# A change to a kernel

A Trainium2 kernel in raw Bass. Each change is traced through the code before it is run; then its result is given, and at the end why.

## The inputs

From the reference program:

~~~python
kernel_name = 'mk_xattn_seq_d4_seqx_r8_04a61a'
~~~

The reference program's inputs, by name, type and shape:

~~~text
x: float32 [16, 128, 256]
ctx_2048: float32 [16, 128, 256]
mask_Bx1x2048_bf1: bool [16, 1, 256]
mask_1x1xSxS2_fc1: float32 [1, 1, 128, 128]
mask_Bx1xSxS2_ff1: float32 [16, 1, 128, 128]
L0_xattn_ln1_scale: float32 [256]
L0_xattn_ln1_offset: float32 [256]
L0_xattn_wq1: float32 [256, 2048]
L0_xattn_bq1: float32 [2048]
L0_xattn_wk1: float32 [256, 2048]
L0_xattn_bk1: float32 [2048]
L0_xattn_wv1: float32 [256, 2048]
L0_xattn_bv1: float32 [2048]
L0_xattn_wo1: float32 [2048, 256]
L0_xattn_bo1: float32 [256]
L0_xattn_bias_k1: float32 [1, 1, 16, 128]
L0_xattn_bias_v1: float32 [1, 1, 16, 128]
L0_xattn_ln2_scale: float32 [256]
L0_xattn_ln2_offset: float32 [256]
L0_xattn_wq2: float32 [256, 2048]
L0_xattn_bq2: float32 [2048]
L0_xattn_wk2: float32 [256, 2048]
L0_xattn_bk2: float32 [2048]
L0_xattn_wv2: float32 [256, 2048]
L0_xattn_bv2: float32 [2048]
L0_xattn_wo2: float32 [2048, 256]
L0_xattn_bo2: float32 [256]
L0_xattn_bias_k2: float32 [1, 1, 16, 128]
L0_xattn_bias_v2: float32 [1, 1, 16, 128]
L0_xattn_ln_mlp_scale: float32 [256]
L0_xattn_ln_mlp_offset: float32 [256]
L0_xattn_w_fc1: float32 [256, 1024]
L0_xattn_b_fc1: float32 [1024]
L0_xattn_w_fc2: float32 [1024, 256]
L0_xattn_b_fc2: float32 [256]
L1_xattn_Wq: float32 [128, 128]
L1_xattn_bq: float32 [128]
L1_xattn_Wk: float32 [128, 128]
L1_xattn_bk: float32 [128]
L1_xattn_Wv: float32 [128, 128]
L1_xattn_bv: float32 [128]
L2_xattn_ln1_s: float32 [256]
L2_xattn_ln1_b: float32 [256]
L2_xattn_w_qkv: float32 [256, 768]
L2_xattn_b_qkv: float32 [768]
L2_xattn_w_ao: float32 [256, 256]
L2_xattn_b_ao: float32 [256]
L2_xattn_ln2_s: float32 [256]
L2_xattn_ln2_b: float32 [256]
L2_xattn_w_q: float32 [256, 256]
L2_xattn_b_q: float32 [256]
L2_xattn_w_kv: float32 [256, 512]
L2_xattn_b_kv: float32 [512]
L2_xattn_w_co: float32 [256, 256]
L2_xattn_b_co: float32 [256]
L2_xattn_ln3_s: float32 [256]
L2_xattn_ln3_b: float32 [256]
L2_xattn_w1: float32 [256, 1024]
L2_xattn_b1: float32 [1024]
L2_xattn_w2: float32 [1024, 256]
L2_xattn_b2: float32 [256]
L3_xattn_Wq: float32 [128, 128]
L3_xattn_Wk: float32 [128, 128]
L3_xattn_Wv: float32 [128, 128]
L3_xattn_Wo: float32 [128, 128]
L3_xattn_ln_q_g: float32 [128]
L3_xattn_ln_q_b: float32 [128]
L3_xattn_ln_kv_g: float32 [128]
L3_xattn_ln_kv_b: float32 [128]
L3_xattn_ffn_ln_g: float32 [128]
L3_xattn_ffn_ln_b: float32 [128]
L3_xattn_W1: float32 [128, 256]
L3_xattn_b1: float32 [256]
L3_xattn_W2: float32 [256, 128]
L3_xattn_b2: float32 [128]
~~~

## The kernel

This version passes the check below. Parts that the changes do not touch are left out, as marked.

~~~python
from contextlib import ExitStack
import numpy as np
import concourse.bass as bass
from concourse import mybir
from concourse.alu_op_type import AluOpType as ALU
F32 = mybir.dt.float32
F32R = mybir.dt.float32r
I32 = mybir.dt.int32
U8 = mybir.dt.uint8
ACT = mybir.ActivationFunctionType
X_AXIS = mybir.AxisListType.X
P = 128
B = 16
# ... lines 14 to 28 left out
ROUNDS = B // SLOTS
# ... lines 30 to 33 left out
PACK = 4
# ... lines 35 to 42 left out
class FeedForward:
    def __init__(self, sem):
        self.chain = sem("ff_chain")
        self.rows_normed = sem("ff_rows_normed")
        self.turned = sem("ff_turned")
        self.in_ready = sem("ff_in_ready")
        self.up_ready = sem("ff_up_ready")
        self.hidden_ready = sem("ff_hidden_ready")
        self.down_ready = sem("ff_down_ready")
        self.x_added = sem("ff_x_added")
class FeedForward3:
    def __init__(self, sem):
        self.chain = sem("ff3_chain")
        self.x_copied = sem("ff3_x_copied")
        self.turned = sem("ff3_turned")
# ... lines 58 to 61 left out
        self.hidden_ready = sem("ff3_hidden_ready")
        self.down_ready = sem("ff3_down_ready")
class Masked:
    def __init__(self, sem, name):
# ... lines 66 to 72 left out
        self.turned = sem(f"{name}_turned")
# ... lines 74 to 93 left out
        self.x_added = sem(f"{name}_x_added")
class Packed:
    def __init__(self, sem, name):
# ... lines 97 to 121 left out
        self.x_added = sem(f"{name}_x_added")
# ... lines 123 to 133 left out
def inverse_root(dve, chain, out, var, shifted, work):
    chain.link(dve.tensor_scalar(shifted, var, EPS, None, ALU.add))
    chain.link(dve.tensor_scalar(out.bitcast(I32), shifted.bitcast(I32), -0.5, 1597463007.0,
                                 ALU.mult, ALU.add))
    for _ in range(3):
        chain.link(dve.scalar_tensor_tensor(work, out, -0.5, out, ALU.mult, ALU.mult))
        chain.link(dve.tensor_tensor(work, work, shifted, ALU.mult))
        chain.link(dve.scalar_tensor_tensor(out, work, 1.5, out, ALU.add, ALU.mult))
def row_statistics(dve, chain, rows, stats, idle):
# ... lines 143 to 146 left out
    dve.sem_inc(idle, 1)
# ... lines 148 to 156 left out
def over_groups(engine, window):
# ... lines 158 to 160 left out
    with engine.Fori(0, PAIRS // 2 - 1) as i:
# ... lines 162 to 167 left out
def over_windows(engine, window):
    window(-1, 1, False, False, True, 0)
    window(0, 0, True, False, True, 0)
    with engine.Fori(0, B // SLOTS - 1) as i:
# ... lines 172 to 175 left out
def over_steps(engine, window):
# ... lines 177 to 179 left out
    with engine.Fori(0, B // SLOTS - 2) as i:
# ... lines 181 to 186 left out
def after(engine, sem, count):
    if not isinstance(count, int) or count > 0:
        engine.wait_ge(sem, count)
# ... lines 190 to 192 left out
def program(nc, t, out, outer):
    def sem(name):
        return outer.enter_context(nc.semaphore(name))
# ... lines 196 to 201 left out
    norm_rows = sbuf(outer, "norm_rows", [P, SLOTS, D])
# ... lines 203 to 213 left out
    b_up = sbuf(outer, "b_up", [P, 2, F0 // P])
# ... lines 215 to 309 left out
    idle = sem("idle")
# ... lines 311 to 344 left out
    x_added = sem("x_added")
    later_loaded = sem("later_loaded")
    weights2_loaded = sem("weights2_loaded")
# ... lines 348 to 362 left out
    n3.turned = sem("n3_turned")
# ... lines 364 to 386 left out
    small_loads += [(b_up[:, 0, :], column("L0_xattn_b_fc1")), (b_up[:, 1, :], column("L2_xattn_b1"))]
# ... lines 388 to 425 left out
    def _(pe):
# ... lines 427 to 441 left out
        def turn_normed(layer):
            with pe.Fori(0, ROUNDS) as i:
                r = ROUNDS * layer + i
# ... lines 445 to 450 left out
        def pairs(layer):
            pe.wait_ge(normed_low_ready, DC * ROUNDS * (layer + 1))
# ... lines 453 to 482 left out
            def window(g, k, pair, core, carry, following):
                gg = g + PAIRS * GROUPS * layer
                for b in range(GROUP):
# ... lines 486 to 501 left out
                            pe.wait_ge(probs_copied, ss - 1)
                        for h in range(2):
                            last = pe.transpose(wide_turned[:, h * P:(h + 1) * P], probs0[:, a, h, 0:P], ident[:, :])
                        last.then_inc(probs_turned, 1)
                    if following and b != 2:
                        project(gg + 1, k + 1, pair_number(layer, pair, k + 1), (0, 2, None, 5)[b])
                    if following and b == 2:
                        project(gg + 1, k + 1, pair_number(layer, pair, k + 1), 3)
                    if turns:
                        pe.wait_ge(probs_copied, ss)
                        pe.wait_ge(v_copied, 2 * gg + (b + 1) // 2)
                        if carry or layer or b >= 3:
                            pe.wait_ge(heads_split, ss - 2 + GROUP)
                        for h in range(2):
                            last = pe.matmul(wide_heads[a % 2][:, h * P:(h + 1) * P], v0[parity][:, a, h * P:(h + 1) * P],
                                             probs_t0[:, a, h, :], start=True, stop=True)
                        last.then_inc(heads_ready, 1)
                    if b >= 2 and core or b < 2 and carry:
                        a = (b - 2) % GROUP
                        slot = (k if b >= 2 else k - 1) // GROUPS % 2
                        pe.wait_ge(heads_split, ss - 1 + GROUP)
                        if a % 2 == 0 and (carry or layer):
                            pe.wait_ge(x_added, 2 * gg + b // 2 - 1 + ADD_CREDIT)
                        for h in range(2):
                            w = slice(h * D, (h + 1) * D)
                            last = product3(out_bank[:, a % 2 * D:(a % 2 + 1) * D], heads_high[:, h, a, :], heads_low[:, h, a, :],
                                            weights_high[slot][:, 3, w], weights_low[slot][:, 3, w], h == 0, h == 1)
                        if a % 2:
                            last.then_inc(out_ready, 1)
                    if following and b in (0, 2):
                        project(gg + 1, k + 1, pair_number(layer, pair, k + 1), (1, None, 4)[b])
# ... lines 533 to 547 stand in the diff
                        last = pe.matmul(bank[1 + f // 2][:, (f % 2) * D:(f % 2 + 1) * D], w_up[:, c, f * P:(f + 1) * P],
# ... lines 549 to 554 stand in the diff
                            pe.wait_ge(s.hidden_ready, F0 // P * r + f + 1)
# ... lines 556 to 561 stand in the diff
                    pe.wait_ge(s.k_low, 2 * b + j // (HN // 2) + 1)
                if j % PACK == 0:
                    pe.wait_ge(s.spread, PACKS * b + j // PACK + 1)
            if j >= 2 and core or j < 2 and carry:
                pe.wait_ge(s.exp_ready, HN * b + j - 1)
            if core:
                for unit in range(UNITS):
                    last = pe.matmul(score_bank[j % 2][:, unit * D:(unit + 1) * D], q_spread[u][:, j, unit * P:(unit + 1) * P],
                                     k_packed[u][:, j // PACK, :], start=True, stop=True)
                last.then_inc(s.scores, 1)
            if j >= 2 and core or j < 2 and carry:
                if carry or j >= 4:
                    pe.wait_ge(s.probs_copied, HN * b + j - 3)
                for c in range(UNITS):
                    for unit in range(UNITS):
                        last = pe.transpose(turn_bank[j % 2][:, (UNITS * c + unit) * P:(UNITS * c + unit + 1) * P],
                                            probs[j % 2][:, unit * D + c * P:unit * D + (c + 1) * P], ident[:, :])
                last.then_inc(s.probs_turned, 1)
            if j % PACK == 2 and (j > 2 and core or j == 2 and carry):
                g = (j - 2) // PACK - 1 if j > 2 else PACKS - 1
                v = vn[u] if j > 2 else vn[1 - u]
                if g == 0:
                    pe.wait_ge(s.v_ready, b + 1)
                pe.wait_ge(s.probs_copied, HN * b + j - 2)
                if carry or j > 6:
                    pe.wait_ge(s.sums_copied, PACKS * b + (j - 2) // PACK - 1)
                for c in range(UNITS):
                    for n in range(PACK):
                        last = pe.matmul(sum_bank[n * QUAD:(n + 1) * QUAD, 0:D], v[:, c, PACK * g + n, :],
                                         probs_t[(PACK * g + n) % 8][:, c * D:(c + 1) * D], start=c == 0, stop=c == UNITS - 1)
                last.then_inc(s.sums, 1)
# ... lines 593 to 612 left out
        def packed_sums_turned(s, b, core):
# ... lines 614 to 617 left out
            else:
                pe.wait_ge(s.x_added, b - 1)
# ... lines 620 to 623 left out
        def layer1():
# ... lines 625 to 633 left out
            def window(b, u, core, carry, following, turn):
                for j in range(HN if core or following else PACK * 2 + 2):
# ... lines 636 to 648 left out
                    if following and j == 12:
                        if carry:
                            pe.wait_ge(s.x_added, b)
# ... lines 652 to 658 left out
        def layer2(cross):
            s = n2
            pe.wait_ge(attention2_loaded, loads2_count)
            def window(b, u, core, carry, following, ahead, next_turn, ahead_turn):
                n = b + B * cross
                for j in range(STEPS):
                    g = STEPS * n + j
                    turns = j >= 2 and core or j < 2 and carry
                    if core:
# ... lines 668 to 670 left out
                        after(pe, s.masked, g - 1)
                        pe.matmul(score_bank[j % 2][:, :], qn[u][:, j // 2 * P:(j // 2 + 1) * P], km[u][:, j * BANK:(j + 1) * BANK],
                                  start=True, stop=True).then_inc(s.scores, 1)
                    if turns:
                        pe.wait_ge(s.exp_ready, g - 1)
                        after(pe, s.probs_copied, g - 2)
# ... lines 677 to 679 left out
                    if following and j == 0:
                        pe.wait_ge(s.in_ready, n + 2)
                        after(pe, s.qk_ready, n + 1)
# ... lines 683 to 694 left out
                    if carry and j == 2:
                        pe.wait_ge(s.sums_copied, STEPS * n)
                        after(pe, s.x_added, n - 1)
# ... lines 698 to 705 left out
                    if ahead and j == 3:
# ... lines 707 to 716 left out
                        last.then_inc(s.turned, 1)
                    if turns:
# ... lines 719 to 722 left out
                        after(pe, s.sums_copied, g - 3)
# ... lines 724 to 734 left out
        def layer3():
            s = n3
            pe.wait_ge(packed_ready, 2)
            def window(b, u, core, carry, following, turn):
                for j in range(HN if core or following else PACK * 2 + 2):
                    if core or carry:
                        packed_core(s, b, u, j, core, carry)
                    if following and j == 1:
# ... lines 743 to 748 left out
                        last.then_inc(s.turned, 1)
# ... lines 750 to 767 left out
                    if following and j == 12:
                        if carry:
                            pe.wait_ge(s.x_added, b)
# ... lines 771 to 777 left out
        def feed_forward3():
            s = ff3
            with pe.Fori(0, ROUNDS) as i:
                for u in range(SLOTS):
                    b = SLOTS * i + u
                    pe.wait_ge(s.x_copied, b + 1)
                    for n in range(2):
                        last = pe.transpose(bank[u][:, n * P:(n + 1) * P], placed[u][:, 0, n * P:(n + 1) * P], ident[:, :])
                    last.then_inc(s.turned, 1)
                for u in range(SLOTS):
                    b = SLOTS * i + u
                    pe.wait_ge(s.rows_normed, b + 1)
                    for n in range(2):
                        last = pe.transpose(bank[2 + u][:, n * P:(n + 1) * P], norm3[u][:, 0, n * P:(n + 1) * P], ident[:, :])
                    last.then_inc(s.turned_back, 1)
                for u in range(SLOTS):
                    b = SLOTS * i + u
                    pe.wait_ge(s.in_ready, b + 1)
                    for f in range(2):
                        last = pe.matmul(bank[4 + u][:, f * D:(f + 1) * D], w3_up[:, f * P:(f + 1) * P], ln_t3[u][:, 0, :],
                                         start=True, stop=True)
                    last.then_inc(s.up_ready, 1)
                for u in range(SLOTS):
                    b = SLOTS * i + u
                    pe.wait_ge(s.hidden_ready, 2 * (b + 1))
                    for f in range(2):
                        last = pe.matmul(bank[6 + u][:, 0:D], w3_down[:, f, :], hidden3[u][:, f, :], start=f == 0, stop=f == 1)
                    last.then_inc(s.down_ready, 1)
        turn_context()
        for layer in range(2):
            turn_normed(layer)
            pairs(layer)
        feed_forward(0, weights0_loaded)
# ... lines 811 to 817 stand in the diff
    def _(act):
        def split_context():
            for g in range(GROUPS):
                for c in range(DC):
                    act.wait_ge(rows_turned, DC * g + c + 1)
                    act.activation(ctx_high[:, c, g * TOK:(g + 1) * TOK], bank[2 * (g % 2) + c][:, :], ACT.Copy)\
                       .then_inc(ctx_high_ready, 1)
        def split_normed(layer):
            with act.Fori(0, ROUNDS) as i:
                for c in range(DC):
                    act.wait_ge(normed_ready, DC * (ROUNDS * layer + i) + c + 1)
                    act.sem_inc(idle, 1)
                    act.activation(normed_high[:, c, ds(i * SLOTS * P, SLOTS * P)], normed[:, c, :], ACT.Copy)\
                       .then_inc(normed_high_ready, 1)
        def pairs(layer):
            def copy_keys(gg, k, h):
                slot, n = k // GROUPS % 2, k % GROUPS
                keys = k0[k % 2]
                act.wait_ge(qk_ready, 4 * gg + 2 + h + 1)
                if n < 2:
                    act.activation(keys[:, h, :, P:P + 1], columns[slot][:, 2:3, h:h + 1].broadcast_to([P, GROUP, 1]), ACT.Copy)
                act.activation(keys[:, h, :, 0:P], project_bank[h][:, :].rearrange("p (b k) -> p b k", b=GROUP), ACT.Identity,
                               bias=columns[slot][:, 1, h:h + 1]).then_inc(k_copied, 1)
            def window(g, k, pair, core, carry, following):
                gg = g + PAIRS * GROUPS * layer
                for b in range(GROUP):
                    ss = GROUP * gg + b
                    turns = b > 0 and core or b == 0 and carry
                    a = (b - 1) % GROUP
                    if turns:
                        act.wait_ge(probs_turned, ss)
                        act.activation(probs_t0[:, a, :, :], wide_turned[:, 0:2 * P].rearrange("p (h q) -> p h q", h=2), ACT.Copy)\
                           .then_inc(probs_copied, 1)
                    if core:
                        act.wait_ge(max_ready, ss + 1)
                        for h in range(2):
                            last = act.activation(probs0[:, b, h, :], wide_scores[b % 2][:, h * KEYS0:(h + 1) * KEYS0], ACT.Exp,
                                                  bias=neg_max0[:, b, h:h + 1], accum_out=sums0[:, b, h:h + 1])
                        last.then_inc(exp_ready, 1)
                    if turns:
                        slot = (k if b else k - 1) // GROUPS % 2
                        act.wait_ge(heads_ready, ss)
                        for h in range(2):
                            last = act.activation(heads_high[:, h, a, :], wide_heads[a % 2][:, h * P:(h + 1) * P], ACT.Identity,
                                                  bias=columns[slot][:, 3, h:h + 1])
                        last.then_inc(heads_high_ready, 1)
                    if following and b in (1, 2):
                        copy_keys(gg + 1, k + 1, b - 1)
# ... lines 866 to 881 stand in the diff
                if j % PACK == 2 and (carry or j >= 10):
                    act.wait_ge(s.sums, PACKS * b + (j - 2) // PACK - 1)
                act.activation(probs_t[(j - 2) % 8][:, :], turn_bank[j % 2][:, :], ACT.Copy).then_inc(s.probs_copied, 1)
            if core:
                act.wait_ge(s.max_ready, HN * b + j + 1)
                for unit in range(UNITS):
                    part = slice(unit * D, (unit + 1) * D)
                    last = act.activation(probs[j % 2][:, part], score_bank[j % 2][:, part], ACT.Exp,
                                          bias=neg_max[j % 2][:, unit:unit + 1])
                last.then_inc(s.exp_ready, 1)
        def packed_high(s, b, u, j, at, q_bias, k_bias):
            n = b + 1
            for half in range(2):
                for name, projected, target, bias, ready in (("q", s.q_projected, q_packed[1 - u], q_bias, s.q_high),
                                                             ("k", s.k_projected, k_packed[1 - u], k_bias, s.k_high)):
                    if j == at[name] + half:
                        act.wait_ge(projected, 2 * n + half + 1)
                        if bias is None:
                            last = act.activation(target[:, 2 * half:2 * half + 2, :],
                                                  aux[2 * half][:, :].rearrange("p (g d) -> p g d", g=2), ACT.Copy)
                        else:
                            for k in range(2):
                                g = 2 * half + k
                                last = act.activation(target[:, g, :], aux[2 * half][:, k * D:(k + 1) * D], ACT.Identity,
                                                      bias=bias[:, g:g + 1])
                        last.then_inc(ready, 1)
        def layer1():
            s = n1
            act.wait_ge(packed_ready, 1)
            def window(b, u, core, carry, following, turn):
                for j in range(HN if core or following else PACK * 2 + 2):
# ... lines 913 to 917 left out
            act.wait_ge(s.x_added, B)
            act.activation(std_t[:, :, :], std_t[:, :, :], ACT.Sqrt).then_inc(std_ready, 1)
        def layer2(cross):
            s = n2
            norm = 3 + cross
            def window(b, u, core, carry, following, ahead, next_turn, ahead_turn):
                n = b + B * cross
                for j in range(STEPS):
                    g = STEPS * n + j
                    turns = j >= 2 and core or j < 2 and carry
                    if following and j == 1:
                        act.wait_ge(s.projected, n + 2)
                        for c in range(DC):
                            act.activation(qn[1 - u][:, c * P:(c + 1) * P], aux[1][:, c * P:(c + 1) * P], ACT.Identity,
                                           bias=b_q2[:, cross, c:c + 1], scale=SCALE2)
                        for c in range(DC):
                            last = act.activation(kn[1 - u][:, c * P:(c + 1) * P], aux[1][:, (DC + c) * P:(DC + c + 1) * P],
                                                  ACT.Identity, bias=b_qk2[:, cross, 1, c:c + 1])
                        last.then_inc(s.qk_ready, 1)
                    if turns:
                        act.wait_ge(s.probs_turned, g - 1)
                        after(act, s.sums, g - 3)
# ... lines 940 to 943 left out
                    if j >= 1 and core or j == 0 and carry:
                        act.wait_ge(s.max_ready, g)
                        k = (j - 1) % 2
                        for h in range(PACK):
                            part = slice(h * P, (h + 1) * P)
                            last = act.activation(probs[k][:, part], scores_masked[k][:, part], ACT.Exp, bias=neg_max[k][:, h:h + 1])
# ... lines 950 to 953 left out
                    if ahead and j == 3:
                        act.wait_ge(s.turned, n + 3)
                        for c in range(DC):
                            last = act.activation(rows_t[u][:, c, :], aux[0][:, c * P:(c + 1) * P], ACT.Identity,
                                                  bias=norm_offset[:, norm, c:c + 1], scale=norm_scale[:, norm, c:c + 1])
# ... lines 959 to 962 left out
        def layer3():
            s = n3
            def window(b, u, core, carry, following, turn):
                for j in range(HN if core or following else PACK * 2 + 2):
                    if core or carry:
                        packed_core(s, b, u, j, core, carry)
                    if following and j == 6:
                        act.wait_ge(s.turned_back, b + 2)
                        act.sem_inc(idle, 1)
                        act.activation(x[:, ds(b + 1, 1), :].rearrange("p a d -> p (a d)"), aux[0][:, 0:D], ACT.Identity,
                                       bias=ln3[:, 1:2], scale=ln3[:, 0:1])
                        act.activation(keys_in[:, :], aux[0][:, D:2 * D], ACT.Identity,
                                       bias=ln3[:, 3:4], scale=ln3[:, 2:3]).then_inc(s.in_ready, 1)
                    if carry and j == 8:
                        act.wait_ge(s.heads_turned, b)
                        act.activation(heads_t[0][:, :], aux[1][:, 0:D], ACT.Copy).then_inc(s.heads_copied, 1)
                    if following:
                        packed_high(s, b, u, j, dict(q=8, k=11), None, None)
            over_windows(act, window)
        def feed_forward3():
            s = ff3
            with act.Fori(0, ROUNDS) as i:
                for u in range(SLOTS):
                    act.wait_ge(s.turned_back, SLOTS * i + u + 1)
                    act.activation(ln_t3[u][:, 0, :], bank[2 + u][:, 0:D], ACT.Identity, bias=ln3[:, 5:6], scale=ln3[:, 4:5])\
                       .then_inc(s.in_ready, 1)
                for u in range(SLOTS):
                    act.wait_ge(s.up_ready, SLOTS * i + u + 1)
                    for f in range(2):
                        act.activation(hidden3[u][:, f, :], bank[4 + u][:, f * D:(f + 1) * D], ACT.Gelu, bias=b3_up[:, f:f + 1])\
                           .then_inc(s.hidden_ready, 1)
        split_context()
        for layer in range(2):
            split_normed(layer)
            pairs(layer)
        feed_forward(0, 2, ACT.Gelu)
# ... lines 999 to 1005 stand in the diff
    def _(dve):
        def spread_over(tile, shape, axis):
            return tile.unsqueeze(axis).broadcast_to(shape)
        def split_context():
            for g in range(GROUPS):
                tok = slice(g * TOK, (g + 1) * TOK)
                for c in range(DC):
                    dve.wait_ge(ctx_high_ready, DC * g + c + 1)
                    dve.tensor_tensor(ctx_low[:, c, tok], bank[2 * (g % 2) + c][:, :], ctx_high[:, c, tok].bitcast(F32),
                                      ALU.subtract).then_inc(ctx_low_ready, 1)
        def norm_two(chain, i, sem_ready):
            for u in range(SLOTS):
                chain.mark(dve.bn_stats(stats.sums[:, u, :], x[:, ds(SLOTS * i + u, 1), :].rearrange("p a d -> p (a d)")))
            chain.join()
            dve.sem_inc(idle, 1)
            for u in range(SLOTS):
                chain.mark(dve.bn_aggr(stats.mean_var[:, u, :], stats.sums[:, u, :]))
            chain.join()
            inverse_root(dve, chain, stats.rstd[:, 0:SLOTS], stats.mean_var[:, 0:SLOTS, 1], stats.shifted[:, 0:SLOTS],
                         stats.work[:, 0:SLOTS])
            for u in range(SLOTS):
                dve.tensor_scalar(norm_rows[:, u, :], x[:, ds(SLOTS * i + u, 1), :].rearrange("p a d -> p (a d)"),
                                  stats.mean_var[:, u, 0:1], stats.rstd[:, u:u + 1], ALU.subtract, ALU.mult)\
                   .then_inc(sem_ready, 1)
        NORM_TWO = 2 * SLOTS + 11
        def add_row_bias(chain, i, bias):
            both = x[:, ds(SLOTS * i, SLOTS), :]
            chain.mark(dve.tensor_tensor(both, both, row_bias[:, bias:bias + 1, :].broadcast_to([P, SLOTS, D]), ALU.add))
        def norm_and_split(layer):
            with dve.Fori(0, ROUNDS) as i:
                r = ROUNDS * layer + i
# ... lines 1037 to 1042 left out
                for c in range(DC):
                    dve.tensor_scalar(normed[:, c, :], bank[4][:, c * D:(c + 1) * D], norm_scale[:, layer, c:c + 1],
                                      norm_offset[:, layer, c:c + 1], ALU.mult, ALU.add).then_inc(normed_ready, 1)
# ... lines 1046 to 1049 left out
            dve.wait_ge(split_chain, (NORM_TWO + 1) * ROUNDS * (layer + 1))
        def pairs(layer):
            def copy_queries(gg, k, h):
                slot = k // GROUPS % 2
                dve.wait_ge(qk_ready, 4 * gg + h + 1)
                dve.tensor_scalar(q0[k % 2][:, h, :], project_bank[h][:, :], columns[slot][:, 0, h:h + 1], SCALE0, ALU.add, ALU.mult)\
                   .then_inc(q_copied, 1)
            def copy_values(gg, k, half):
                slot = k // GROUPS % 2
                dve.wait_ge(v_ready, 2 * gg + half + 1)
                dve.tensor_tensor(v0[k % 2][:, 2 * half:2 * half + 2, :], project_bank[half][:, :].rearrange("p (b d) -> p b d", b=2),
                                  value_bias[slot][:, :, :].broadcast_to([P, 2, D]), ALU.add).then_inc(v_copied, 1)
            def window(g, k, pair, core, carry, following):
                gg = g + PAIRS * GROUPS * layer
                for b in range(GROUP):
# ... lines 1065 to 1070 left out
                        dve.wait_ge(exp_ready, ss + 1)
                        chain.link(dve.reciprocal(inverse0[:, b, :], sums0[:, b, :]))
                        for h in range(2):
                            last = dve.tensor_scalar(probs0[:, b, h, 0:P], probs0[:, b, h, 0:P], inverse0[:, b, h:h + 1], None,
                                                     ALU.mult)
                        last.then_inc(probs_ready, 1)
                    if following and b == 0:
                        copy_queries(gg + 1, k + 1, 0)
                    if following and b == 3:
                        copy_values(gg + 1, k + 1, 1)
                    if b > 0 and core or b == 0 and carry:
                        a, slot = (b - 1) % GROUP, (k if b else k - 1) // GROUPS % 2
                        dve.wait_ge(heads_high_ready, ss)
                        for h in range(2):
                            last = dve.scalar_tensor_tensor(heads_low[:, h, a, :], wide_heads[a % 2][:, h * P:(h + 1) * P],
                                                            columns[slot][:, 3, h:h + 1], heads_high[:, h, a, :].bitcast(F32),
                                                            ALU.add, ALU.subtract)
                        last.then_inc(heads_split, 1)
                    if b == 3 and core or b == 1 and carry:
                        done = 2 * gg + b // 2
                        n, half = (k if b == 3 else k - 1) % GROUPS, 1 - b // 2
                        rows = x[:, GROUP * n + 2 * half:GROUP * n + 2 * half + 2, :]
                        dve.wait_ge(out_ready, done)
                        dve.wait_ge(x_added, done - 8 + ADD_CREDIT)
                        dve.tensor_tensor(rows, rows, out_bank[:, :].rearrange("p (b d) -> p b d", b=2), ALU.add).then_inc(x_added, 1)
                    if following and b == 0:
                        copy_queries(gg + 1, k + 1, 1)
                    if following and b == 2:
                        copy_values(gg + 1, k + 1, 0)
            over_groups(dve, window)
            dve.wait_ge(x_added, 8 * PAIRS * (layer + 1) + ADD_CREDIT)
# ... lines 1102 to 1119 stand in the diff
                                             ALU.mult))
                chain.mark(dve.tensor_copy(wk_packed[:, :, part, :], keys.rearrange("p (g r) -> p g r", g=PACKS)))
        def weighted(w, target, sums):
            return dve.tensor_tensor(target.rearrange("p (h e) -> p h e", h=HN), sums,
                                     inverse[:, w % 2, :].unsqueeze(2).broadcast_to([P, HN, sums.shape[2]]), ALU.mult)
        def packed_core(s, b, u, j, core, carry):
            if core:
                dve.wait_ge(s.scores, HN * b + j + 1)
                dve.tensor_reduce(neg_max[j % 2][:, 0:UNITS], score_bank[j % 2][:, :].rearrange("p (a k) -> p a k", a=UNITS),
                                  X_AXIS, ALU.max, negate=True).then_inc(s.max_ready, 1)
            if j % PACK == 3 and (j > 3 and core or j == 3 and carry):
                g = (j - 3) // PACK - 1 if j > 3 else PACKS - 1
                dve.wait_ge(s.sums, PACKS * b + (j - 3) // PACK)
                dve.tensor_copy(sums_copy[:, g, :], sum_bank[:, 0:D]).then_inc(s.sums_copied, 1)
        def packed_low(s, b, u, j, at, q_bias, k_bias):
            n = b + 1
            for half in range(2):
                for name, high, target, bias, quad, ready in (("q", s.q_high, q_packed[1 - u], q_bias, 2, s.q_low),
                                                              ("k", s.k_high, k_packed[1 - u], k_bias, 1, s.k_low)):
                    if j == at[name] + half:
                        dve.wait_ge(high, 2 * n + half + 1)
                        rows = slice(quad * QUAD, (quad + 1) * QUAD)
                        packs = slice(2 * half, 2 * half + 2)
                        full = aux[2 * half][rows, :].rearrange("p (g d) -> p g d", g=2)
                        if bias is None:
                            last = dve.tensor_tensor(target[rows, packs, :], full, target[rows, packs, :].bitcast(F32), ALU.subtract)
                        else:
                            for k in range(2):
                                g = 2 * half + k
                                last = dve.scalar_tensor_tensor(target[rows, g, :], full[:, k, :], bias[rows, g:g + 1],
                                                                target[rows, g, :].bitcast(F32), ALU.add, ALU.subtract)
                        last.then_inc(ready, 1)
        def layer1():
# ... lines 1153 to 1161 left out
            chain.mark(dve.tensor_scalar(self_mask[:, 1, :], self_mask[:, 0, :], NEG_BIG, -NEG_BIG, ALU.mult, ALU.add))
# ... lines 1163 to 1165 left out
            chain.link(dve.tensor_reduce(valid[:, :], mask_rows[:, :, :], X_AXIS, ALU.add))
# ... lines 1167 to 1173 left out
            chain.link(dve.tensor_reduce(part_of_head[:, :], head_of_8[:, 0:3 * PACK].rearrange("p (a h) -> p h a", a=3),
                                         X_AXIS, ALU.add))
            dve.sem_inc(packed_ready, 1)
            KEYS, VALUES, HEADS = 4, 6, 9
            def keys_of(b, u, turn, j):
# ... lines 1179 to 1183 left out
                if j == 0:
                    dve.wait_ge((s.loaded0, s.loaded1)[1 - u], 16 * (turn + 1))
                    chain.link(dve.tensor_tensor(scratch1[:, :], source, mask, ALU.mult))
                    chain.link(dve.tensor_reduce(key_mean[:, :], scratch1[:, :], X_AXIS, ALU.add))
# ... lines 1188 to 1190 left out
                else:
                    dve.tensor_scalar(keys_in[:, :], scratch1[:, :], key_mean[:, 0:1], None, ALU.add).then_inc(s.in_ready, 1)
            def values_of(b, u):
# ... lines 1194 to 1198 left out
                chain.link(dve.tensor_tensor(v, aux[1][:, 0:D].rearrange("p (c d) -> p c d", c=2),
                                             bv1[:, :, :].broadcast_to([P, 2, P]), ALU.add))
# ... lines 1201 to 1223 left out
            def window(b, u, core, carry, following, turn):
                for j in range(HN if core or following else PACK * 2 + 2):
                    if core or carry:
                        packed_core(s, b, u, j, core, carry)
                    if following and j < 3:
                        if core and j == 0:
                            dve.wait_ge(s.v_ready, b + 1)
                        keys_of(b, u, turn, j)
                    if carry and j in (5, 6):
                        moments(b, j - 5)
                    if carry and j == 8:
# ... lines 1235 to 1238 left out
                        dve.tensor_scalar(std_t[:, ds(b - 1, 1), :].rearrange("p a d -> p (a d)"), aux[1][:, D:2 * D], 0.0, None,
                                          ALU.max).then_inc(s.x_added, 1)
# ... lines 1241 to 1246 left out
            dve.wait_ge(s.x_added, B)
# ... lines 1248 to 1250 left out
            for half in range(2):
                part = slice(half * B // 2, (half + 1) * B // 2)
                chain.link(dve.tensor_tensor(hidden[:, :, :], x[:, part, :], x[:, part, :], ALU.mult))
                chain.link(dve.tensor_reduce(var[:, part], hidden[:, :, :], X_AXIS, ALU.add))
            chain.link(dve.tensor_reduce(mean, x[:, :, :], X_AXIS, ALU.add))
# ... lines 1256 to 1266 left out
            chain.link(dve.tensor_tensor(x[:, :, :], x[:, :, :], mean_t[:, :, :], ALU.add))
            chain.link(dve.tensor_tensor(x[:, :, :], x[:, :, :], mask_rows[:, :, :], ALU.mult))
        def layer2(cross):
# ... lines 1270 to 1276 left out
            def norm_row(n, b, u, j):
                chain = Chain(dve, s.norm_chain, NORM * n)
                row = x[:, ds(b, 1), :].rearrange("p a d -> p (a d)")
                if j == 0:
                    chain.mark(dve.bn_stats(stats.sums[:, 0, :], row))
                    chain.join()
                    dve.sem_inc(idle, 1)
# ... lines 1284 to 1288 left out
                elif j == 2:
# ... lines 1290 to 1293 left out
                    chain.link(dve.tensor_tensor(row, row, row_bias[:, 3 + cross, :], ALU.add))
            def window(b, u, core, carry, following, ahead, next_turn, ahead_turn):
                n = b + B * cross
                mask = cross_mask[u] if cross else self_mask
                for j in range(STEPS):
# ... lines 1299 to 1304 left out
                    if core:
                        wide = [P, PACK, P]
                        after(dve, s.exp_ready, g - 1)
# ... lines 1308 to 1313 left out
                    if following and j == 2:
                        dve.wait_ge(s.values, n + 2)
                        after(dve, s.sums, STEPS * n)
                        dve.tensor_tensor(vn[1 - u][:, 0, :, 0:16], aux[0][:, 0:D].rearrange("p (h e) -> p h e", h=HN),
                                          b_v2[:, cross, :].rearrange("p (h e) -> p h e", h=HN), ALU.add).then_inc(s.v_ready, 1)
# ... lines 1319 to 1323 left out
                    if following and cross and j == 3:
                        dve.wait_ge(s.mask_loaded[1 - u], 16 * (next_turn + 1))
                        Chain(dve, s.mask_chain, b + 1).link(
                            dve.tensor_scalar(cross_mask[1 - u][:, 1, :], cross_mask[1 - u][:, 0, :], NEG_BIG, -NEG_BIG,
                                              ALU.mult, ALU.add))
                    if carry and j == 3:
                        dve.wait_ge(s.result, n)
                        row = x[:, ds(b - 1, 1), :].rearrange("p a d -> p (a d)")
                        dve.tensor_tensor(row, row, aux[2][:, D:2 * D], ALU.add).then_inc(s.x_added, 1)
            over_steps(dve, window)
            dve.wait_ge(s.x_added, B * (1 + cross))
        def norm_columns(chain, tiles, outs, sem_ready):
            row_statistics(dve, chain, tiles, stats, idle)
# ... lines 1337 to 1342 left out
        def layer3():
# ... lines 1344 to 1352 left out
            dve.sem_inc(packed_ready, 1)
# ... lines 1354 to 1356 left out
            def prepare(b, u, turn, j, core):
                n = b + 1
                chain = Chain(dve, s.prep_chain, PREP * n)
                if j == 0:
# ... lines 1361 to 1363 left out
                    chain.mark(dve.tensor_tensor(placed_packed[:, 0, :], x[:, ds(n, 1), :].rearrange("p a d -> p (a d)"),
                                                 positions[:, :], ALU.add))
                    dve.wait_ge((s.loaded0, s.loaded1)[1 - u], 16 * (turn + 1))
                    dve.tensor_tensor(placed_packed[:, 1, :], cn[1 - u][:, :], positions[:, :], ALU.add).then_inc(s.placed, 1)
                elif j == 2:
                    chain.steps = 1
                    dve.wait_ge(s.turned, n + 1)
# ... lines 1371 to 1373 left out
                    dve.sem_inc(idle, 1)
# ... lines 1375 to 1388 left out
            def window(b, u, core, carry, following, turn):
                for j in range(HN if core or following else PACK * 2 + 3):
                    if core or carry:
                        packed_core(s, b, u, j, core, carry)
                    if following:
                        prepare(b, u, turn, j, core)
# ... lines 1395 to 1402 left out
                    if carry and j == 10:
                        dve.wait_ge(s.result, b)
                        row = x[:, ds(b - 1, 1), :].rearrange("p a d -> p (a d)")
                        dve.tensor_tensor(row, row, aux[1][:, D:2 * D], ALU.add).then_inc(s.x_added, 1)
# ... lines 1407 to 1412 left out
            over_windows(dve, window)
            dve.wait_ge(s.x_added, B)
        def feed_forward3():
            s = ff3
            steps = SLOTS * (statistics_steps(2) + 1)
            with dve.Fori(0, ROUNDS) as i:
                chain = Chain(dve, s.chain, steps * i)
                for u in range(SLOTS):
                    dve.tensor_scalar(placed[u][:, 0, :], x[:, ds(SLOTS * i + u, 1), :].rearrange("p a d -> p (a d)"), 1.0, None,
                                      ALU.mult).then_inc(s.x_copied, 1)
                for u in range(SLOTS):
                    dve.wait_ge(s.turned, SLOTS * i + u + 1)
                    norm_columns(chain, [bank[u][:, k * P:(k + 1) * P] for k in range(2)],
                                 [norm3[u][:, 0, k * P:(k + 1) * P] for k in range(2)], s.rows_normed)
                    dve.wait_ge(s.rows_normed, SLOTS * i + u + 1)
                for u in range(SLOTS):
                    dve.wait_ge(s.down_ready, SLOTS * i + u + 1)
                    dve.wait_ge(out_stored[u], 16 * (i + 1))
                    dve.scalar_tensor_tensor(result[u][:, :], bank[6 + u][:, 0:D], b3_down[:, 0:1], placed[u][:, 0, :],
                                             ALU.add, ALU.add).then_inc(result_ready, 1)
                dve.wait_ge(result_ready, SLOTS * (i + 1))
            assert chain.steps == steps, (chain.steps, steps)
        dve.sem_inc(x_added, ADD_CREDIT)
        dve.sem_inc(heads_split, GROUP)
        split_context()
        dve.wait_ge(x_loaded, 16 * GROUPS)
        dve.wait_ge(small_loaded, small_count)
        for layer in range(2):
            norm_and_split(layer)
            pairs(layer)
        feed_forward(0, 2)
# ... lines 1444 to 1450 stand in the diff
    def _(pool):
        def copy(target, source):
            source, target = (a.rearrange("p a b -> p (a b)") if len(a.shape) == 3 else a for a in (source, target))
            return pool.tensor_tensor(target, source, zero[:, :].broadcast_to([P, source.shape[1]]), ALU.add)
        chain = Chain(pool, ident_ready)
        chain.link(pool.memset(zero[:, :], 0.0))
        chain.link(pool.memset(ident[:, :], 0.0))
        chain.link(pool.affine_select(out=ident[:, :], in_=ident[:, :], compare_op=ALU.not_equal, fill=1.0, base=0,
                                      pattern=[[-1, P]], channel_multiplier=1))
        pool.sem_inc(weights_split, 1)
        steps = 9
        for layer in range(2):
            with pool.Fori(0, PAIRS // 2) as i:
                for slot in range(2):
                    p = PAIRS * layer + 2 * i + slot
                    chain = Chain(pool, split_steps, steps * p)
                    wh, wl = weights_high[slot], weights_low[slot]
                    pool.wait_ge(pair_loaded, 16 * PAIR_LOADS * (p + 1))
                    pool.wait_ge(x_added, 8 * (p - 1) + ADD_CREDIT)
                    chain.mark(copy(columns[slot][:, :, :], pair_columns[:, :, :]))
                    for kind in range(4):
                        chain.link(copy(wh[:, kind, :], pair_weights[:, kind, :]))
                        chain.mark(pool.tensor_tensor(wl[:, kind, :], pair_weights[:, kind, :], wh[:, kind, :].bitcast(F32),
                                                      ALU.subtract))
                    chain.join()
                    pool.tensor_tensor(value_bias[slot][:, 0, :], pair_rows[:, 0, :], pair_rows[:, 1, :], ALU.subtract)\
                        .then_inc(weights_split, 1)
        pool.wait_ge(x_added, 8 * 2 * PAIRS + ADD_CREDIT)
        for size, target in ((8, head_of_8), (16, head_of_16)):
            n = P // size
# ... lines 1481 to 1486 left out
        pool.sem_inc(heads_known, 3)
        def spread_queries(s):
            with pool.Fori(0, ROUNDS) as i:
# ... lines 1490 to 1498 left out
        def layer2(cross):
            s = n2
            def window(b, u, core, carry, following, ahead, next_turn, ahead_turn):
# ... lines 1502 to 1504 left out
                def spread(m):
                    c, first = m // 2, PACK * m % 8
                    pool.tensor_tensor(km[1 - u][:, m * BANK:(m + 1) * BANK].rearrange("p (h k) -> p h k", h=PACK),
                                       kn[1 - u][:, c * P:(c + 1) * P].unsqueeze(1).broadcast_to(wide),
                                       head_of_16[:, first:first + PACK].unsqueeze(2).broadcast_to(wide), ALU.mult)\
                        .then_inc(s.spread, 1)
                for j in range(STEPS):
                    if core:
                        pool.wait_ge(s.masked, STEPS * n + j + 1)
                        scores = scores_masked[j % 2][:, :].rearrange("p (h k) -> p h k", h=PACK)
                        pool.tensor_tensor(scores, scores, mask[:, 1:2, :].broadcast_to(wide), ALU.add).then_inc(s.mask_added, 1)
# ... lines 1516 to 1529 left out
    def _(sp):
# ... lines 1531 to 1550 left out
        for u in range(SLOTS):
            sp.sem_inc(out_stored[u], 16)
# ... lines 1553 to 1563 left out
        for layer in range(2):
            with sp.Fori(0, PAIRS) as q:
# ... lines 1566 to 1569 left out
        sp.wait_ge(x_added, 8 * 2 * PAIRS + ADD_CREDIT)
# ... lines 1571 to 1575 left out
        def load_contexts(s, free):
            for u in range(SLOTS):
                load_rows((s.loaded0, s.loaded1)[u], u, u)
            with sp.Fori(1, ROUNDS) as i:
# ... lines 1580 to 1582 left out
        def load_masked():
# ... lines 1584 to 1589 left out
            with sp.Fori(1, ROUNDS) as i:
                for u in range(SLOTS):
                    last = B + SLOTS * (i - 1) + u + 1
                    sp.wait_ge(n2.turned, last)
# ... lines 1594 to 1597 left out
        sp.dma_start(w_up[:, :, :], rows("L2_xattn_w1")).then_inc(weights2_loaded, 16)
        sp.dma_start(w_down[:, :, :], rows("L2_xattn_w2")).then_inc(weights2_loaded, 16)
        sp.wait_ge(n1.x_added, B)
        for target, source in loads2:
            sp.dma_start(target, source).then_inc(attention2_loaded, 16)
        sp.wait_ge(n2.x_added, 1)
        load_masked()
        sp.wait_ge(n2.x_added, 2 * B)
        load_contexts(n3, n3.placed)
        with sp.Fori(0, ROUNDS) as i:
# ... lines 1608 to 1611 left out
        for u in range(SLOTS):
            sp.wait_ge(out_stored[u], 16 * (ROUNDS + 1))
# ... lines 1614 to 1637 left out
~~~

## The check

Each version is built for the chip and then run in the instruction-level simulator with its race detector on. The run must end, and the outputs must be finite and agree with the reference within bounds. A version can fail by a data race, a semaphore race, a deadlock, NaN or inf, wrong values, a read of memory that it has not written, or a refusal by the build. The simulator fills memory that was never written with NaN and refuses most reads of bytes that still belong to an earlier tile.

## Change 1, to the kernel above

~~~diff
--- before.py
+++ after.py
@@ -533,15 +533,14 @@
             over_groups(pe, window)
         def feed_forward(which, weights_loaded):
             s = ff
-            pe.wait_ge(weights_loaded, 32)
-            with pe.Fori(0, ROUNDS) as i:
-                r = i + ROUNDS * (which == 2)
+            def turn(r):
                 pe.wait_ge(s.rows_normed, SLOTS * (r + 1))
                 for c in range(DC):
                     for u in range(SLOTS):
                         last = pe.transpose(bank[0][:, (SLOTS * c + u) * P:(SLOTS * c + u + 1) * P],
                                             norm_rows[:, u, c * P:(c + 1) * P], ident[:, :])
                 last.then_inc(s.turned, 1)
+            def products(r, more):
                 pe.wait_ge(s.in_ready, DC * (r + 1))
                 for f in range(F0 // P):
                     for c in range(DC):
@@ -549,6 +548,9 @@
                                          hidden_in[:, c, :], start=c == 0, stop=c == DC - 1)
                     if f % 2:
                         last.then_inc(s.up_ready, 1)
+                if more:
+                    turn(r + 1)
+                after(pe, s.x_added, r)
                 for u in range(SLOTS):
                     for f in range(F0 // P):
                         if u == 0:
@@ -556,6 +558,13 @@
                         last = pe.matmul(bank[5][:, u * D:(u + 1) * D], hidden[:, f, u * P:(u + 1) * P],
                                          w_down[:, f, :], start=f == 0, stop=f == F0 // P - 1)
                 last.then_inc(s.down_ready, 1)
+            first = ROUNDS * which
+            turn(first)
+            pe.wait_ge(weights_loaded, 32)
+            products(first, True)
+            with pe.Fori(1, ROUNDS - 1) as i:
+                products(first + i, True)
+            products(first + ROUNDS - 1, False)
         def packed_core(s, b, u, j, core, carry):
             if core:
                 if j % (HN // 2) == 0:
@@ -811,7 +820,7 @@
         layer1()
         layer2(0)
         layer2(1)
-        feed_forward(2, weights2_loaded)
+        feed_forward(1, weights2_loaded)
         layer3()
         feed_forward3()
     @block.scalar
@@ -866,16 +875,23 @@
             over_groups(act, window)
         def feed_forward(which, norm, function):
             s = ff
-            with act.Fori(0, ROUNDS) as i:
-                r = i + ROUNDS * (which == 2)
+            def scale(r):
                 act.wait_ge(s.turned, r + 1)
                 for c in range(DC):
                     act.activation(hidden_in[:, c, :], bank[0][:, c * D:(c + 1) * D], ACT.Identity, bias=norm_offset[:, norm, c:c + 1],
                                    scale=norm_scale[:, norm, c:c + 1]).then_inc(s.in_ready, 1)
+            def gelus(r, more):
                 for f in range(F0 // P):
                     act.wait_ge(s.up_ready, F0 // P // 2 * r + f // 2 + 1)
                     act.activation(hidden[:, f, :], bank[1 + f // 2][:, (f % 2) * D:(f % 2 + 1) * D], function,
-                                   bias=b_up[:, which // 2, f:f + 1]).then_inc(s.hidden_ready, 1)
+                                   bias=b_up[:, which, f:f + 1]).then_inc(s.hidden_ready, 1)
+                if more:
+                    scale(r + 1)
+            first = ROUNDS * which
+            scale(first)
+            with act.Fori(0, ROUNDS - 1) as i:
+                gelus(first + i, True)
+            gelus(first + ROUNDS - 1, False)
         def packed_core(s, b, u, j, core, carry):
             if j >= 2 and core or j < 2 and carry:
                 act.wait_ge(s.probs_turned, HN * b + j - 1)
@@ -999,7 +1015,7 @@
         layer1()
         layer2(0)
         layer2(1)
-        feed_forward(2, 5, ACT.Gelu_apprx_tanh)
+        feed_forward(1, 5, ACT.Gelu_apprx_tanh)
         layer3()
         feed_forward3()
     @block.vector
@@ -1102,18 +1118,27 @@
         def feed_forward(which, bias):
             s = ff
             steps = NORM_TWO + 1
-            with dve.Fori(0, ROUNDS) as i:
-                r = i + ROUNDS * (which == 2)
+            first = ROUNDS * which
+            def norm(i):
+                r = first + i
                 chain = Chain(dve, s.chain, steps * r)
+                after(dve, s.turned, r)
+                dve.sem_inc(idle, 1)
                 norm_two(chain, i, s.rows_normed)
                 dve.wait_ge(s.rows_normed, SLOTS * (r + 1))
                 add_row_bias(chain, i, bias)
-                dve.wait_ge(s.down_ready, r + 1)
                 chain.join()
+            def add(i):
+                dve.wait_ge(s.down_ready, first + i + 1)
                 both = x[:, ds(SLOTS * i, SLOTS), :]
                 dve.tensor_tensor(both, both, bank[5][:, :].rearrange("p (u d) -> p u d", u=SLOTS), ALU.add)\
                    .then_inc(s.x_added, 1)
-            dve.wait_ge(s.x_added, ROUNDS * (1 + which // 2))
+            norm(0)
+            with dve.Fori(0, ROUNDS - 1) as i:
+                norm(i + 1)
+                add(i)
+            add(ROUNDS - 1)
+            dve.wait_ge(s.x_added, first + ROUNDS)
         def pack_weights(chain, queries, keys):
             for part in range(PACK):
                 chain.mark(dve.tensor_scalar(wq_packed[:, :, part, :], queries.rearrange("p (g r) -> p g r", g=PACKS), SCALE1, None,
@@ -1444,7 +1469,7 @@
         layer1()
         layer2(0)
         layer2(1)
-        feed_forward(2, 5)
+        feed_forward(1, 5)
         layer3()
         feed_forward3()
     @block.gpsimd
~~~

### Trace

1. The hunks in order.
 - PE `feed_forward`: the body is split into `turn(r)` (reads `norm_rows`, writes `bank[0]`, increments `turned`) and `products(r, more)` (banks 1 up for the first product, `bank[5]` for the second). `turn(r + 1)` moves between the two products, a wait `after(pe, s.x_added, r)` is added, and the weights wait comes after the first turn.
 - PE call: `which` goes from 2 to 1.
 - ACT: split into `scale(r)` and `gelus(r, more)`, with `scale(r + 1)` at the end of `gelus`; `b_up` index `which // 2` becomes `which`. ACT call: 2 to 1.
 - DVE: split into `norm(i)` and `add(i)`, `norm(i + 1)` ahead of `add(i)`, with new `after(dve, s.turned, r)` and `sem_inc(idle, 1)`. DVE call: 2 to 1.

2. Trip counts. `B` is 16; `bank[5]` holds SLOTS blocks of D, and `w_up` takes P columns per f. `ROUNDS = B // SLOTS`; with SLOTS 2 it is 8 (the constant's line is left out; other values change nothing in the shape). PE: turn 0, products 0 (turn 1), `Fori(1, 7)` gives products 1..6 (turns 2..7), then products 7. ACT: scale 0, `Fori(0, 7)` gives gelus 0..6 and scales 1..7, then gelus 7. DVE: norm 0, then norms 1..7 with adds 0..6, then add 7. Each part is done 8 times on every engine.

3. Numbering across the two calls. `first = ROUNDS * which` is 0, then 8, equal to the former `ROUNDS * (which == 2)`. `b_up[:, which, ...]` is 0 and 1, where `small_loads` puts `L0_xattn_b_fc1` and `L2_xattn_b1`. All three engines' calls are changed to 1, so no engine is left at 16. The final DVE wait `first + ROUNDS` is 8, then 16, as before.

4. `norm_rows` has one buffer `[P, SLOTS, D]`. Can norm(1) overwrite rows that turn 0 still reads? norm(1) waits `turned >= 1`, incremented by the last transpose of turn 0, and the Trainium skill's TensorE page says matmuls start and complete in program order. Middle: norm(4) waits 4, which is turns 0..3. Second call: norm(0) has r = 8 and waits 8, already reached. With r = 0 as an int, `after` skips. The overwrite is ordered.

5. `bank[0]`. turn(r + 1) writes it while ACT might read round r. `products(r)` begins with `pe.wait_ge(s.in_ready, DC * (r + 1))`, and ACT increments `in_ready` on each of the DC activations that read the bank. So the read of round r is complete before turn(r + 1). Round 0: wait DC, then turn 1. The sharing of `bank[0]` in the loop is closed here, since nothing else touches `bank[0]` in the loop.

6. The earlier first turn. Moving the weights wait behind it leaves only `rows_normed >= SLOTS * (first + 1)` before `bank[0]` is written. DVE gives that increment only after its own `wait_ge(x_added, 8 * PAIRS * (layer + 1) + ADD_CREDIT)` in `pairs`, or `wait_ge(s.x_added, B * (1 + cross))` in `layer2`. Those adds end the previous chain: heads, output product, add. Thus the earlier readers precede. The weights are used only in `products`, still behind the wait of 32.

7. `hidden_in`. ACT writes round r + 1 in scale(r + 1); PE reads round r in the up products. By then ACT has waited in gelus r for the last `up_ready`, and also waits `turned >= r + 2`, whose transposes are issued behind all up products. Both orders hold.

8. Up banks and `hidden`. Up products of r + 1 overwrite banks from `bank[1]` up; PE has passed `hidden_ready` for each f at u == 0 of the down product of r, so the Gelu reads are done. ACT's Gelu of r + 1 writes `hidden` only after `up_ready` of r + 1, and those products stand behind the down products of r in PE order. No overlap with the second product remains.

9. `bank[5]`. Previously, was the DVE's add before the next down product ordered by the DVE's norm; now norm(r + 1) precedes add(r), so that link is gone. The replacement is `after(pe, s.x_added, r)`: round 1 waits 1 (add 0 done), round 7 waits 7, second call's first round waits 8. add(r) waits `down_ready >= first + i + 1`. PE write and DVE read of this bank therefore never meet; while DVE reads it, PE works in banks 1 to 4.

10. Deadlock? PE: up 0, then turn 1 needs norm(1), which needs turned 1 only. Then down 0 needs hidden_ready 0, which ACT gives before scale 1. DVE then add 0 on down_ready 1. Middle, r = 3: turn 4 needs norm(4), which DVE reaches after add(2), needing down 2, already issued ahead of up 3. Down 3 needs x_added 3, which is add(2). scale 4 needs turn 4, placed before down 3, and gelus 3 comes before scale 4. Last: up 7, no turn, down 7 on x_added 7, then add 7. Every wait looks back along a queue, so no cycle forms.

11. `x`. norm(i + 1) reads and biases rows `SLOTS * (i + 1)`, add(i) writes rows `SLOTS * i`: disjoint. add(i) reads what `add_row_bias` wrote in norm(i), one trip earlier; norm(i) ended with `chain.join()`, and `rows_normed` is waited before the bias overwrites rows that the normalising reads. The final `x_added` wait covers the later layers.

12. Chain count: 2 bn_stats, 2 bn_aggr, 2 + 9 of `inverse_root` make 15, `NORM_TWO = 2 * SLOTS + 11`; one bias add makes 16 = `steps`. The base `steps * r` continues through both calls. `stats` buffers are rewritten only after join and `rows_normed`, so their reads are over. The Chain class itself is left out.

13. Legality and expressions. `first + i` has an int on the left, as `ROUNDS * layer + i` does; `ds` with ints occurs as `ds(b + 1, 1)` at b = -1. The new wait on `turned` is separated from `bn_stats` by the `idle` increment, which nobody in the printed lines waits on. A wait directly ahead of the dynamically sliced add has the same form as the printed wait on `s.result` with its `ds(b - 1, 1)` row. No operand changes engine or memory.

14. Users elsewhere: the SP wait before reloading `w_up` and `w_down` is left out. The ff semaphores keep their totals per round, and `x_added` of 8 still follows all down products of call 0.

15. Weighing. No race, cycle or miscount was found. The riskiest new access is the down product overwriting `bank[5]` ahead of the DVE's add, closed by `after(pe, s.x_added, r)`; next is `norm_rows`, closed by `after(dve, s.turned, r)`. The forecast is a pass, with doubt only over lines left out.

Verdict before the run: it passes the check (chance of passing: 90 in 100).

### Result

The version passed the check.

## Why change 1 passed

A near version failed with a data race:

~~~text
RaceCondition: Single-core race (core 0)
WRITE(norm_rows) without proper synchronization with prior op READ(norm_rows) which is PE instruction #6241, but this WRITE is only synchronized with PE instructions through #6240.
Prior Instruction I-4941 :  PE Matmult wait:S[ff_rows_normed]>=2 out=[dt.float32@bank0_set:[[512, 128], [1, 128]]] in=[dt.float32@ident_set:[[128, 128], [1, 128]], dt.float32@norm_rows_set:[[512, 128], [1, 128]]] start_tensor_calc=True stop_tensor_calc=True is_transpose=True tile_size=(128, 128) tile_position=(0, 0) 
[cut]
~~~

From that version to this one:

~~~diff
--- before.py
+++ after.py
@@ -1123,4 +1123,6 @@
                 r = first + i
                 chain = Chain(dve, s.chain, steps * r)
+                after(dve, s.turned, r)
+                dve.sem_inc(idle, 1)
                 norm_two(chain, i, s.rows_normed)
                 dve.wait_ge(s.rows_normed, SLOTS * (r + 1))
~~~

The easiest place to break is the single buffer `norm_rows`. In the passing kernel each DVE trip waited on `s.down_ready` for `r + 1`. On PE that increment stands behind the same round's transposes, so the next trip could not overwrite rows still being read.

The change moves that wait into `add(i)`, and `norm(i + 1)` now runs ahead of `add(i)`. The replacement is `after(dve, s.turned, r)`. `turned` is incremented by the last transpose of `turn`, and the TensorE page says matmuls start and complete in program order. So `norm(1)` waits for 1, which covers all of turn 0.

The near version lacks that line and `dve.sem_inc(idle, 1)`. Its message names a WRITE of `norm_rows` against PE #6241, with synchronization only through #6240. The printed reader, I-4941, waits `S[ff_rows_normed]>=2` and writes `bank0_set`: the first transpose of `turn(0)`. The writer is cut; it is likely a `tensor_scalar` of `norm(1)`.

The deciding rule comes from the message: the overwrite must be synchronized with the prior read. The other exposed reuse, `bank[5]`, is kept by `after(pe, s.x_added, r)`; a version without that line is not shown here.

The trace in hindsight. The forecast was right. Step 4 decided it: it asked whether `norm(1)` could overwrite rows that turn 0 still reads, and closed that with the wait on `turned`, the very line the near version lacks. Step 9 closed `bank[5]` soundly and step 10's order of waits recounts correctly.

The SLOTS value of 2 in step 2 was assumed; the message's wait `>=2` agrees with `SLOTS * (r + 1)` at round 0. Steps 6, 12 and 14 rested partly on left-out lines: the earlier users of `bank[0]`, the Chain class, and the SP reload. The pass shows that the check found no fault there; it settles nothing about the chip.

To carry over. When a software pipeline moves the next round's producer ahead of the wait that ended the previous round, list each single buffer that the old order protected and find a new wait on its last reader, here `turned` for `norm_rows` and `x_added` for `bank[5]`.
